# A change to a kernel

A Trainium2 kernel in raw Bass. Each change is traced through the code before it is run; then its result is given, and at the end why.

## The inputs

From the reference program:

~~~python
kernel_name = 'mk_flamingo_gated_d2_seqx_r4_74d05b'
~~~

The reference program's inputs, by name, type and shape:

~~~text
x: float32 [8, 256, 256]
ctx_512: float32 [8, 120, 128]
g_xattn: float32 [2]
g_ffn: float32 [2]
L0_xattn_Wq: float32 [256, 256]
L0_xattn_bq: float32 [256]
L0_xattn_Wk: float32 [128, 256]
L0_xattn_bk: float32 [256]
L0_xattn_Wv: float32 [128, 256]
L0_xattn_bv: float32 [256]
L0_ffn_gate_w: float32 [12, 256]
L0_ffn_expert_bias: float32 [12]
L0_ffn_w1: float32 [8, 512, 256]
L0_ffn_w2: float32 [8, 256, 512]
L1_xattn_Wq: float32 [256, 256]
L1_xattn_bq: float32 [256]
L1_xattn_Wk: float32 [128, 256]
L1_xattn_bk: float32 [256]
L1_xattn_Wv: float32 [128, 256]
L1_xattn_bv: float32 [256]
L1_xattn_Wo: float32 [256, 256]
L1_xattn_bo: float32 [256]
L1_ffn_weight: float32 [256, 256]
L1_ffn_bias: float32 [256]
~~~

## The kernel

This version passes the check below. Parts that the changes do not touch are left out, as marked.

~~~python
import itertools
from contextlib import ExitStack
import concourse.bass as bass
import numpy as np
from concourse import mybir
ALU = mybir.AluOpType
ACT = mybir.ActivationFunctionType
AX = mybir.AxisListType.X
F32, F32R, BF16, F16, I32 = (mybir.dt.float32, mybir.dt.float32r, mybir.dt.bfloat16, mybir.dt.float16,
                             mybir.dt.int32)
P = 128
B, S, D = 8, 256, 256
LK = 120
U = S // P
TILES = B * U
XP = D + 2
KP = LK + 12
VP = D + 12
C = D // P
E_ALL, E_FFN, FF = 12, 8, 512
# ... lines 21 to 26 left out
BLOCKS = 2 * TILES + E_FFN - 1
PAIRS = (BLOCKS + 1) // 2
Y_ROWS, ZEROS = 1 + 2 * TILES * P + 2 * P, 4 * CHUNK
HEADS, DK = 16, 16
NB = 4
# ... lines 32 to 57 left out
def build(nc, x, ctxT, wq0T, wk0, wv0, bq0, bk0, bv0, gateT, gbias, wmoe, wq1, wk1, wv1, wo1,
          bq1, bk1, bv1, bo1, wfT, bf, gains, c_ident, c_tri, c_count, c_token, c_head, out):
    ctx = ExitStack()
    with ctx:
        HB = B // 2 * LK
        def sb(name, shape, dt=F32, stack=ctx):
            return stack.enter_context(nc.sbuf_tensor(name, shape, dt))
        def sem(name):
            return ctx.enter_context(nc.semaphore(name))
        two = [ctx.enter_context(nc.psum_tensor(f"two{i}", [P, 1024], F32)) for i in range(4)]
        bank = [two[i // 2][:, i % 2 * 512:i % 2 * 512 + 512] for i in range(8)]
# ... lines 69 to 113 left out
        wq1_sb = sb("wq1_sb", [P, C, D])
        bo1_sb = sb("bo1_sb", [2, D])
# ... lines 116 to 127 left out
        before = sb("before", [P, E_FFN + 1, E_FFN + 1], F32, con)
# ... lines 129 to 135 left out
        lim2 = sb("lim2", [P, BLOCKS + 4], F32, con)
# ... lines 137 to 159 left out
        prob = sb("prob", [P, 2, U * LK], F32, att)
# ... lines 161 to 170 left out
        first = sb("first", [P, 2, E_FFN + 1], F32, rt)
# ... lines 172 to 182 left out
        onecol = sb("onecol", [P, TILES, BLOCKS, 2], F16, rt)
        tokcol = sb("tokcol", [P, TILES, BLOCKS, 2], F16, rt)
        cmp = sb("cmp", [P, BLOCKS + 4, 2 * E_FFN], F32, rt)
        blk = sb("blk", [P, BLOCKS + 4], F32, rt)
        blks = sb("blks", [P, 2, PAIRS], F32, rt)
        spare = sb("spare", [P, 2], F32, rt)
        second = sb("second", [P, BLOCKS], F32, rt)
        unused = sb("unused", [P, BLOCKS], F32, rt)
# ... lines 191 to 197 left out
        th = sb("th", [P, FF], F32, ex_)
        gate = sb("gate", [P, 2, FF], F32, ex_)
        gh = sb("gh", [P, 2, FF], F32R, ex_)
        gl = sb("gl", [P, 2, FF], F32R, ex_)
# ... lines 202 to 206 left out
        kpart = sb("kpart", [P, 2, C * LK])
        pad0 = sb("pad0", [P, 2 * XP - 2 * C * LK])
# ... lines 209 to 215 stand in the diff
        ql = sb("ql", [P, 2, C, S], F32R)
        xT2 = sb("xT2", [P, C, S])
# ... lines 218 to 226 left out
        xn_sb = sb("xn_sb", [P, TILES * D])
        one2 = sb("one2", [2, P], F32R)
# ... lines 229 to 237 stand in the diff
        mean3 = sb("mean3", [P, 2, U, 2])
        var3 = sb("var3", [P, 2, U])
# ... lines 240 to 246 stand in the diff
        rsum2 = sb("rsum2", [P, C, HEADS])
        att_o = sb("att_o", [P, C, U, P])
        oT = sb("oT", [P, C, S])
        amx = sb("amx", [P, B + 2])
# ... lines 251 to 260 left out
        sxn = sb("sxn", [P, P], F32R)
        zf = sb("zf", [P, 2, 2 * D], BF16)
# ... lines 263 to 270 stand in the diff
        (merge_pe, merge_act, merge_dve, kq_done, kq_ok, v0_done, v0_ok) = sems(
            "merge_pe merge_act merge_dve kq_done kq_ok v0_done v0_ok")
# ... lines 273 to 275 left out
        (xT_done, xT_copied, spread_ok, scores_done, max_done, exp_done, probT_done, probT_copied, pv_done, x1_done,
         gsum_done, gate_ok0, wvT_done, wvT_kept, wvg_done, vg_ok, var0_ok, rstd0_ok, var1_ok, rstd1_ok) = sems(
# ... lines 278 to 280 left out
        split_h, split_l = sems("split_h split_l")
        (pairs_ok, rank_done, dif_ok, ex_ok, onerow_ok, onerow_used, slots_done, slots_kept, blocks_kept, goals_kept, iota_ok, zeroed) = sems(
            "pairs_ok rank_done dif_ok ex_ok onerow_ok onerow_used slots_done slots_kept blocks_kept goals_kept iota_ok "
            "zeroed")
        (xq_ok, xgT_done, xh_ok, xl_ok, h_done, th_ok, gate_ok, g_done, gh_ok, gl_ok, y_done, y_kept) = sems(
            "xq_ok xgT_done xh_ok xl_ok h_done th_ok gate_ok g_done gh_ok gl_ok y_done y_kept")
        (x2_ok, st2_ok, var2_ok, rstd2_ok, xn2_ok, xt_done, xt_ok, q_done, q_ok, ql_ok, kp_ok, know_ok, v_ok,
         sel_ok, s_done, max_ok, nmx_ok, nt_done, nmT_ok, st_done, e_ok, pv_done2, vT_ok, w_done, o_ok, ot_done, oT_ok,
         bo_ok, bv_done, wo_done, x3_ok, var3_ok, rstd3_ok, xn3_ok, amax_ok, vT_last, xc3_last, rowmax_ok,
         y_first) = sems(
            "x2_ok st2_ok var2_ok rstd2_ok xn2_ok xt_done xt_ok q_done q_ok ql_ok kp_ok know_ok v_ok sel_ok "
            "s_done max_ok nmx_ok nt_done nmT_ok st_done e_ok pv_done2 vT_ok w_done o_ok ot_done oT_ok bo_ok bv_done wo_done "
            "x3_ok var3_ok rstd3_ok xn3_ok amax_ok vT_last xc3_last rowmax_ok "
            "y_first")
        (red_ok, red_done, scale_ok, scale2_ok, one2_ok, sxn_ok, wf8_ok, ym_ok, yf_ok, yt_ok, y8_done, y8T_ok, acc_done,
         zf_ok, of_ok) = sems(
# ... lines 297 to 331 left out
        X_LOADS = ((0, 1), (1, 4), (4, 6), (6, 8))
        def x_load(b):
            return next(k for k, (lo, hi) in enumerate(X_LOADS) if lo <= b < hi)
        def x_here(eng, b):
            lo, hi = X_LOADS[x_load(b)]
            eng.wait_ge(x_in[x_load(b)], 16 * (hi - lo))
# ... lines 338 to 372 left out
        def _(sp):
            xv = x.rearrange("(b p u) n -> p b u n", p=P, u=U)
            x4 = x_sb[:].rearrange("p (b u n) -> p b u n", b=B, u=U)[:, :, :, 0:D]
            sp.dma_start(ctxT_sb[:], ctxT).then_inc(ctx_in, 16)
            sp.dma_start(x4[:, 0], xv[:, 0]).then_inc(x_in[0], 16)
            sp.dma_start(gate_sb[:, :, 0:E_ALL], gateT).then_inc(gate_in, 16)
            sp.dma_start(gbias_sb[:], gbias.partition_broadcast(P)).then_inc(gate_in, 16)
            sp.wait_ge(wq_in, 32)
# ... lines 381 to 383 left out
            for m in range(LOADS):
# ... lines 385 to 392 left out
                if m == 0:
                    for b in range(4, B):
                        sp.dma_start(x4[:, b], xv[:, b]).then_inc(x_in[x_load(b)], 16)
                    for dst, src in late:
                        sp.dma_start(dst, src).then_inc(con_in, 16)
                    sp.dma_start(bv1_sb[:], bv1.rearrange("o (c p) -> p (o c)", p=P),
                                 allow_slow_non_contiguous=True).then_inc(con_in, 16)
            sp.dma_start(wf_sb[:], wfT).then_inc(wf_in, 16)
# ... lines 401 to 406 left out
            for dst, src in ((wq1_sb, wq1), (bq1_sb, bq1), (wo1_sb, wo1)):
                sp.dma_start(dst[:], src).then_inc(l1_in, 16)
            sp.dma_start(bo1_sb[:], bo1.partition_broadcast(2)).then_inc(l1_in, 16)
# ... lines 410 to 414 left out
            sp.wait_ge(y_done, BLOCKS)
            sp.dma_start(bf_sb[:], bf.partition_broadcast(3)).then_inc(wf_in, 16)
            for k in range(2):
                sp.wait_ge(y_stored[k], 16 * ((BLOCKS + 1 - k) // 2))
# ... lines 419 to 428 left out
        def _(pool):
            pool.dma_start(ident[:], c_ident).then_inc(id_in, 16)
            pool.dma_start(gains_sb[:], gains.partition_broadcast(P)).then_inc(cst_in, 16)
            pool.dma_start(tri[:], c_tri).then_inc(cst_in, 16)
            pool.dma_start(count[:], c_count).then_inc(cst_in, 16)
            pool.dma_start(token[:], c_token).then_inc(cst_in, 16)
            pool.dma_start(kmask[:], c_head).then_inc(cst_in, 16)
# ... lines 436 to 446 left out
            def root0(k):
                lo, hi = ROOTS0[k]
# ... lines 449 to 451 left out
                pool.tensor_tensor(std0[:, lo:hi, :], var0[:, lo:hi, :], rstd0[:, lo:hi, :], ALU.mult).then_inc(rstd0_ok, 1)
            def root1(k):
                lo, hi = ROOTS1[k]
# ... lines 455 to 460 left out
            def low(n):
                pool.wait_ge(split_h, n + 1)
                c = cols(n, CHUNK)
                pool.tensor_tensor(wl[:, c], wl[:, c].bitcast(F32), wh[:, c], ALU.subtract).then_inc(split_l, 1)
# ... lines 465 to 519 left out
            def split_keys(b):
# ... lines 521 to 523 left out
                pool.tensor_tensor(kpart[:, 1], kt1[:, cols(b, C * LK)], kpart[:, 0], ALU.subtract).then_inc(kp_ok, 1)
# ... lines 525 to 528 left out
            pool.wait_ge(goals_kept, 1)
            pool.wait_ge(zeroed, 16 * ZERO_LOADS)
            for n in range(BLOCKS):
# ... lines 532 to 540 stand in the diff
            pool.memset(vnow[:, :, :, DK + 1:2 * DK], 0.0)
            pool.memset(vnow[:, :, :, DK:DK + 1], 1.0)
            values_of(0)
# ... lines 544 to 551 left out
        def _(act):
            for dst, src in ((wk0_sb, wk0), (bk0_sb, bk0)):
                act.dma_start(dst[:], src).then_inc(wk_in, 16)
            for dst, src in ((wq0_sb, wq0T), (bq0_sb, bq0)):
                act.dma_start(dst[:], src).then_inc(wq_in, 16)
            act.dma_start(wv0_sb[:], wv0).then_inc(wv_in, 16)
            act.dma_start(bv0_sb[:], bv0.partition_broadcast(P)).then_inc(wv_in, 16)
# ... lines 559 to 561 left out
            def gains_of():
                act.wait_ge(cst_in, IN_CST)
# ... lines 564 to 579 left out
            def spread_std(b):
                if b == 0:
                    act.wait_ge(id_in, 16)
# ... lines 583 to 694 left out
            act.wait_ge(con_in, IN_CON)
# ... lines 696 to 716 left out
            def gh_of(i, k):
                wait(act, g_done, 2 * i + k + 1)
                wait(act, y_done, 2 * i + k - 1)
                nc.scalar.activation(gh[:, k, :], bank[4 + k][:], ACT.Copy).then_inc(gh_ok, 1)
            def keep_y(i, k):
                wait(act, y_done, 2 * i + k + 1)
                wait(act, y_stored[k], 16 * i)
                nc.scalar.activation(y_sb[:, k, :], bank[6 + k][:, 0:D], ACT.Copy).then_inc(y_kept, 1)
            def slot(i, k):
                if live(i, k, 4):
                    xh_of(*ahead_of(i, k, 4))
                if live(i, k, 5):
                    norm_of(*ahead_of(i, k, 5))
                if live(i, k, 3):
                    th_of(*ahead_of(i, k, 3))
                if live(i, k, 0):
                    keep_y(i, k)
                if live(i, k, 2):
                    gh_of(*ahead_of(i, k, 2))
            def pair(i):
                slot(i, 0)
                slot(i, 1)
# ... lines 739 to 755 left out
            def mask_keys(b):
                act.wait_ge(kp_ok, b + 1)
                wait(act, st_done, 2 * (b - 1))
                for k in range(2):
                    ins = nc.scalar.activation(know[:, b % 2, :, k, :], kpart[:].rearrange("p s (c k) -> p (s c) k", c=C),
                                               ACT.Copy, scale=kmask[:, k:k + 1])
                ins.then_inc(know_ok, 1)
            def copy_q(b):
                act.wait_ge(q_done, b + 1)
                wait(act, st_done, 2 * (b - 1))
                for m in range(C):
                    ins = nc.scalar.activation(qh[:, b % 2, m, :], query_bank(b)[:, m * S:(m + 1) * S], ACT.Identity,
                                               bias=bq1_sb[:, m:m + 1])
                ins.then_inc(q_ok, 1)
# ... lines 770 to 800 left out
            def scale_last():
                act.wait_ge(rstd3_ok, B)
                act.wait_ge(xc3_last, U)
                act.wait_ge(rowmax_ok, 1)
                for u in range(U):
# ... lines 806 to 829 stand in the diff
            copy_values(0, 0)
            norm2(2)
            for t in range(3, B + 2):
                if 0 <= t - 3:
                    copy_values(t - 3, 1)
                if t - 1 < B:
                    copy_xT2(t - 1)
                    mask_keys(t - 1)
# ... lines 838 to 845 left out
                if t - 1 < B:
                    copy_q(t - 1)
# ... lines 848 to 899 left out
            rescale(6)
            rescale(7)
# ... lines 902 to 907 stand in the diff
                for u in range(U):
                    ins = dve.bn_stats(stat_t[:, u, :], tile_of(b, u))
# ... lines 910 to 915 left out
            def stats0(b):
                x_here(dve, b)
                spreads(b, stat0, mean0)
                dve.tensor_reduce(var0[:, b, :], mean0[:, b, :, 1:3], AX, ALU.add).then_inc(var0_ok, 1)
            def sum_queries():
                dve.wait_ge(wq_in, 32)
# ... lines 922 to 929 left out
            def copy_biases():
                dve.wait_ge(merge_pe, BIASES)
                dve.tensor_copy(biases[:], bank[1][:, 0:C + 2]).then_inc(merge_dve, 1)
            def scale_values():
                dve.wait_ge(wv_in, 32)
# ... lines 935 to 937 left out
            def values_by_gate():
                dve.wait_ge(wvg_done, 1)
                own.mark(dve.tensor_scalar(bvg[:, D:VP], bank[4][:, E_ALL:2 * E_ALL], gain[:, 0:1], None, ALU.mult))
                dve.tensor_scalar(vg[:, D:VP], bank[4][:, 0:E_ALL], gain[:, 0:1], None, ALU.mult).then_inc(vg_ok, 1)
                own.settle()
# ... lines 943 to 945 left out
            def centre_gate():
                dve.wait_ge(gsum_done, 1)
                at = kq[:, :, 0:C * KP].rearrange("p b (c k) -> p b c k", k=KP)[:, :, :, LK:KP]
                total = bank[2][:, 0:E_ALL].unsqueeze(1).to_broadcast([P, B, E_ALL])
                for c in range(C):
                    own_gate = gate_sb[:, c, 0:E_ALL].unsqueeze(1).to_broadcast([P, B, E_ALL])
                    ins = dve.scalar_tensor_tensor(at[:, :, c, :], total, 2.0 / D, own_gate, ALU.mult, ALU.add)
                ins.then_inc(gate_ok0, 1)
            def max0_of(b):
                dve.wait_ge(scores_done, b + 1)
                wait(dve, exp_done, b - 1)
                at = bank[6 + b % 2][:, 0:U * KP].rearrange("p (u k) -> p u k", u=U)
# ... lines 958 to 964 left out
            def add_x1(b):
                dve.wait_ge(pv_done, b + 1)
                at = two[1][:].rearrange("p (u n) -> p u n", u=U)
# ... lines 968 to 972 left out
                for u in range(U):
                    ins = dve.scalar_tensor_tensor(tile_of(b, u), at[:, u, 0:D], rsum[:, u:u + 1], tile_of(b, u), ALU.mult,
# ... lines 975 to 982 left out
            def then(ins):
                own.mark(ins)
                own.settle()
            def wide(ap, n):
                return ap.unsqueeze(2).to_broadcast([P, ap.shape[1], n])
            def over(ap, n):
                return ap.unsqueeze(1).to_broadcast([P, n, ap.shape[1]])
            def logits_of(lo, hi):
                dve.wait_ge(gate_in, 32)
                dve.wait_ge(rstd1_ok, root_of(hi - 1, ROOTS1))
                t, n = slice(U * lo, U * hi), U * (hi - lo)
                then(dve.tensor_tensor(logits[:, t, :], logits[:, t, :], wide(x3[:, t, D], E_ALL), ALU.mult))
                then(dve.tensor_tensor(logits[:, t, :], logits[:, t, :], over(gbias_sb[:, 0:E_ALL], n), ALU.add))
            def highest(k, src):
                then(dve.tensor_reduce(top[:, k], src, AX, ALU.max))
            def mark_highest(k, src):
                then(dve.tensor_tensor(marked, src, wide(top[:, k], E_ALL), ALU.is_equal))
                then(dve.scalar_tensor_tensor(marked, marked, -64.0, over(count[:, 0:E_ALL], TILES), ALU.mult, ALU.add))
            def keep_first(k):
                then(dve.tensor_reduce(pick[:], marked, AX, ALU.min))
                then(dve.tensor_tensor(hot[:, k], marked, wide(pick[:], E_ALL), ALU.is_equal))
            def leave():
                then(dve.scalar_tensor_tensor(logits, hot[:, 0], -3.0e38, logits, ALU.mult, ALU.add))
            stats0(0)
# ... lines 1007 to 1018 stand in the diff
            dve.memset(before[:, E_FFN, E_FFN:E1], 1.0)
            dve.memset(part[:, 0, E_FFN:E1], -float(P))
            dve.memset(part[:, 1, E_FFN:E1], 0.0)
            dve.tensor_scalar(block0[:], count[:, 0:E_FFN], float(P), None, ALU.mult)
# ... lines 1023 to 1028 stand in the diff
            stats0(5)
            max0_of(1)
            stats0(6)
# ... lines 1032 to 1034 left out
            stats0(7)
# ... lines 1036 to 1072 left out
            dve.tensor_tensor(dif[:], top[:, 1, :], top[:, 0, :], ALU.subtract).then_inc(dif_ok, 1)
# ... lines 1074 to 1084 left out
            dve.tensor_tensor(place[:], ranks, over(block0[:], TILES), ALU.add)
            then(dve.tensor_tensor(ahead[:], part[:].unsqueeze(2).to_broadcast([P, 2, E1, E1]),
                                   before[:].unsqueeze(1).to_broadcast([P, 2, E1, E1]), ALU.mult))
            then(dve.tensor_reduce(first[:], ahead[:], AX, ALU.add))
            dve.tensor_tensor(move1[:], first[:, 0, 0:E_FFN], to_1[:], ALU.add)
            then(dve.scalar_tensor_tensor(move2[:], first[:, 1, 0:E_FFN], first[:, 0, E_FFN:E1], first[:, 0, 0:E_FFN], ALU.add,
                                          ALU.subtract))
            dve.scalar_tensor_tensor(over1[:], ranks, float(P), over(move1[:], TILES), ALU.is_ge, ALU.mult)
            then(dve.scalar_tensor_tensor(over2[:], ranks, 2.0 * P, over(move2[:], TILES), ALU.is_ge, ALU.mult))
# ... lines 1094 to 1100 left out
            then(dve.scalar_tensor_tensor(row[:].rearrange("p t k -> p (t k)"), up[:], -BLOCK_UP, pos[:], ALU.add,
                                          ALU.subtract))
# ... lines 1103 to 1105 left out
            then(dve.tensor_tensor(onecol[:], cols_are[:].unsqueeze(1).to_broadcast([P, TILES, BLOCKS, 2]),
                                   by_two(col[:], TILES, BLOCKS), ALU.is_equal))
            then(dve.tensor_tensor(tokcol[:], onecol[:], by_two(token16[:], TILES, BLOCKS), ALU.mult))
# ... lines 1109 to 1111 left out
                                  by_two(row[:, 4 * n:4 * n + 4], 4, P), ALU.is_equal).then_inc(onerow_ok, 1)
            dve.wait_ge(xn_stored, 16 * B)
            dve.tensor_scalar(spare[:], token[:, 0:2], 2.0 * TILES * P + 1.0, None, ALU.add)
# ... lines 1115 to 1125 stand in the diff
                ins = dve.scalar_tensor_tensor(blk_i[:] if k == 2 else blks[:, k, :], blk[:, n:n + BLOCKS:2],
                                               float(E_FFN ** (k + 1)), blks[:, k - 1, :] if k else blk[:, 0:BLOCKS:2],
                                               ALU.mult, ALU.add)
# ... lines 1129 to 1131 left out
            dve.tensor_scalar(second[:], bank[3][:, 0:BLOCKS], 0.0, float(TILES * P), ALU.is_lt, ALU.mult)
            for k in range(2):
                ins = dve.tensor_scalar(unused[:, k::2], bank[3][:, k:BLOCKS:2], 0.0, spare[:, k:k + 1], ALU.is_equal, ALU.mult)
# ... lines 1135 to 1139 left out
            def low(n):
                dve.wait_ge(split_h, n + 1)
                c = cols(n, CHUNK)
                own.mark(dve.tensor_tensor(wl[:, c], wl[:, c].bitcast(F32), wh[:, c], ALU.subtract))
            for n in range(POOL_LOWS, CHUNKS):
                low(n)
            def weights(part):
# ... lines 1147 to 1152 left out
                elif part == 1:
                    then(dve.tensor_scalar(cw[:], wval[:].rearrange("p k t -> p (k t)"), gain[:, 1:2], 0.5, ALU.mult, ALU.mult))
                    then(dve.tensor_tensor(wgt[:], wgt[:], wval[:], ALU.subtract))
# ... lines 1156 to 1167 left out
            def xl_of(i, k):
                wait(dve, xh_ok, 2 * i + k + 1)
                dve.tensor_tensor(xl[:, k, :], bank[k][:, 0:D], xh[:, k, :], ALU.subtract).then_inc(xl_ok, 1)
# ... lines 1171 to 1174 left out
            def gl_of(i, k):
                wait(dve, gh_ok, 2 * i + k + 1)
                dve.tensor_tensor(gl[:, k, :], bank[4 + k][:], gh[:, k, :], ALU.subtract).then_inc(gl_ok, 1)
            def slot(i, k):
                if live(i, k, 4):
                    xl_of(*ahead_of(i, k, 4))
                if live(i, k, 3):
                    gate_of(*ahead_of(i, k, 3))
                if live(i, k, 2):
                    gl_of(*ahead_of(i, k, 2))
            def pair(i):
                slot(i, 0)
                slot(i, 1)
            def quantise_wf(n):
# ... lines 1189 to 1194 left out
                dve.scalar_tensor_tensor(wf8[:], wfe[:].bitcast(F32), LEAST, wf_sb[:], ALU.max,
                                         ALU.subtract).then_inc(wf8_ok, 1)
            def pair_xz(i):
                for k in range(2):
                    slot(i, k)
# ... lines 1200 to 1203 left out
            dve.wait_ge(wf_in, 16)
            dve.tensor_reduce(red[:, 1:2], wf_sb[:], AX, ALU.max, apply_absolute_value=True).then_inc(red_ok, 1)
            gate_of(0, 0)
            slot(-1, 0)
            dve.wait_ge(red_done, 1)
            own.mark(dve.tensor_reduce(red[:, 3:4], bank[7][:, 0:P], AX, ALU.max))
            slot(-1, 1)
            for n, (i, k) in enumerate(((0, 0), (0, 1), (1, 0), (1, 1), (2, 0), (2, 1))):
                slot(i, k)
                if n < 3:
                    weights(n)
                elif n == 3:
                    scale_of_wf()
                else:
# ... lines 1218 to 1224 stand in the diff
                if b == 0:
                    dve.wait_ge(y_first, 16)
# ... lines 1227 to 1248 left out
            def low_q(b):
                dve.wait_ge(q_ok, b + 1)
                for m in range(C):
                    ins = dve.scalar_tensor_tensor(ql[:, b % 2, m, :], query_bank(b)[:, m * S:(m + 1) * S], bq1_sb[:, m:m + 1],
                                                   qh[:, b % 2, m, :], ALU.add, ALU.subtract)
                ins.then_inc(ql_ok, 1)
            def maxima(b, u, p):
                dve.wait_ge(s_done, 2 * b + u + 1)
                src = ring(ring_of_scores(b, u) + p)[:].rearrange("p (j n) -> p j n", j=2)[:, :, 0:HG * LK]
                dve.tensor_reduce(nm[:, u, 2 * HG * p:2 * HG * (p + 1)].rearrange("p (j h) -> p j h", j=2),
                                  src.rearrange("p j (h k) -> p j h k", k=LK), AX, ALU.max, negate=True).then_inc(max_ok, 1)
            def split_max(b):
                dve.wait_ge(max_ok, 4 * b + 4)
                wait(dve, nt_done, b)
                at = nmx[:].rearrange("p u (j i) -> p (u j) i", i=2 * DK)
                src = nm[:].rearrange("p u (j i) -> p (u j) i", i=HG)
                then(dve.tensor_copy(at[:, :, 0:2 * HG:2].bitcast(F32R), src))
                dve.tensor_tensor(at[:, :, 1:2 * HG:2], src, at[:, :, 0:2 * HG:2], ALU.subtract).then_inc(nmx_ok, 1)
            def divide(b, r):
                dve.wait_ge(w_done, 2 * b + r + 1)
                wait(dve, ot_done, 2 * (b - 1) + r + 1)
                at = turned(b, r).rearrange("p (h d) -> p h d", d=2 * DK)
                then(dve.reciprocal(rsum2[:, r, :], at[:, :, DK]))
                dve.tensor_tensor(att_o[:, r].rearrange("p u (h d) -> p (u h) d", d=DK), at[:, :, 0:DK],
                                  wide(rsum2[:, r, :], DK), ALU.mult).then_inc(o_ok, 1)
# ... lines 1274 to 1296 left out
            def largest_of(b):
                dve.wait_ge(xn3_ok, b + 1)
                dve.tensor_reduce(amx[:, b:b + 1], xn_sb[:, cols(b, U * D)], AX, ALU.max,
                                  apply_absolute_value=True).then_inc(amax_ok, 1)
# ... lines 1301 to 1304 left out
            def largest_of_last():
# ... lines 1306 to 1312 left out
                dve.tensor_tensor(amx[:, B - 1:B + 1], rowmax[:], rstd3[:, (B - 1) % 2, :], ALU.mult).then_inc(amax_ok, 1)
            def split_bf():
                dve.wait_ge(wf_in, 32)
# ... lines 1316 to 1341 stand in the diff
            split_max(0)
            for u in range(U):
                combine(1, u)
                stats2(1, u)
            spread2(1)
            dve.tensor_scalar(sxn[:], ident[:], 0.0, None, ALU.mult)
            dve.tensor_scalar(bfn[:].rearrange("p (k n) -> p k n", k=U), over(ident[:], U), 0.0, None, ALU.mult)
            dve.wait_ge(bv_done, 1)
            then(dve.scalar_tensor_tensor(bon[:], bank[1][0:2, 0:D], -1.0, bo1_sb[:], ALU.mult, ALU.subtract))
            then(dve.tensor_copy(boh[:], bon[:]))
            dve.scalar_tensor_tensor(bo2[:], boh[:].bitcast(F32), ident[0:2, 1:2], bon[:], ALU.mult,
                                     ALU.subtract).then_inc(bo_ok, 1)
            for t in range(2, B + 1):
                if t < B:
                    combine(t, 0)
# ... lines 1357 to 1369 left out
                maxima(t - 1, 0, 0)
                maxima(t - 1, 0, 1)
                divide(t - 2, 0)
                maxima(t - 1, 1, 0)
                divide(t - 2, 1)
                maxima(t - 1, 1, 1)
# ... lines 1376 to 1389 left out
            dve.wait_ge(amax_ok, B + 1)
            dve.tensor_reduce(red[:, 0:1], amx[:], AX, ALU.max, apply_absolute_value=True).then_inc(red_ok, 1)
# ... lines 1392 to 1412 left out
            dve.scalar_tensor_tensor(sxn[0:3, :], sxh[:].bitcast(F32), ident[0:3, 2:3], sxp[:], ALU.mult,
                                     ALU.subtract).then_inc(sxn_ok, 1)
# ... lines 1415 to 1440 left out
        def _(pe):
            def transpose_wk():
                pe.wait_ge(id_in, 16)
                pe.wait_ge(wk_in, 32)
# ... lines 1445 to 1447 left out
            def transpose_x0(b):
                if b == 0:
                    pe.wait_ge(id_in, 16)
                x_here(pe, b)
                wait(pe, xT_copied, b)
                for c in range(C):
                    for u in range(U):
                        k = (2 * b + u) * XP + c * P
# ... lines 1456 to 1461 stand in the diff
                              skip_group_check=True)
            def merge():
# ... lines 1464 to 1481 left out
            def keys_by_query(n):
# ... lines 1483 to 1486 left out
                elif n >= 4:
# ... lines 1488 to 1491 left out
                pe.matmul(keys_bank(n), w, ctxT_sb[:, h * HB:(h + 1) * HB], start=True, stop=True,
                          skip_group_check=True).then_inc(kq_done, 1)
            def gate_sums():
                pe.wait_ge(gate_in, 32)
# ... lines 1496 to 1500 left out
            def transpose_wv():
                pe.wait_ge(wv_in, 32)
# ... lines 1503 to 1506 left out
            def values_gate():
                pe.wait_ge(gate_ok0, 1)
                pe.wait_ge(wvT_kept, 1)
                for k in range(2):
                    for c in range(C):
                        ins = pe.matmul(bank[4][:, k * E_ALL:(k + 1) * E_ALL], wvT[:, k, c, :],
                                        kq[:, 0, c * KP + LK:(c + 1) * KP], start=c == 0, stop=c == C - 1,
                                        skip_group_check=True)
                ins.then_inc(wvg_done, 1)
            def values0(b):
# ... lines 1517 to 1524 left out
                pe.matmul(dst, ctxT_sb[:, cols(b, LK)], vg[:], start=True, stop=True,
                          skip_group_check=True).then_inc(v0_done, 1)
            def scores0(b):
# ... lines 1528 to 1532 left out
                for u in range(U):
                    dst = bank[6 + b % 2][:, u * KP:(u + 1) * KP]
                    for c in range(C):
                        pe.matmul(dst, xT[:, b, c, u, :], kq[:, b, cols(c, KP)], start=c == 0, stop=False,
                                  skip_group_check=True)
                    ins = pe.matmul(dst[:, 0:LK], spread0[:, b % 2, u, :], kq[:, b, C * KP:C * KP + LK], start=False,
                                    stop=True, skip_group_check=True)
                ins.then_inc(scores_done, 1)
            def transpose_prob(b):
                pe.wait_ge(exp_done, b + 1)
                wait(pe, probT_copied, b)
                for u in range(U):
                    ins = pe.transpose(bank[0][0:LK, u * P:(u + 1) * P], prob[:, b % 2, u * LK:(u + 1) * LK], ident[:])
# ... lines 1546 to 1556 left out
            def products1(lo, hi):
                for n, (what, m, h) in list(enumerate(P1))[lo:hi]:
                    wait(pe, p1_act, n - 3)
                    if n == 0:
                        pe.wait_ge(con_in, IN_CON)
                        pe.wait_ge(exp_done, B)
                    elif n == 1:
                        pe.wait_ge(v0_ok, B)
                    elif n == 3:
                        pe.wait_ge(probT_copied, B)
                    if what == "kt1":
                        ins = pe.matmul(p1_bank(n)[:, 0:HB], wk1_sb[:, m * P:(m + 1) * P], ctxT_sb[:, h * HB:(h + 1) * HB],
                                        start=True, stop=True)
                    else:
                        ins = pe.matmul(p1_bank(n)[0:LK, 0:D], ctxT_sb[:, m * LK:(m + 1) * LK], wv1_sb[:], start=True,
                                        stop=True)
                    ins.then_inc(p1_mm, 1)
# ... lines 1574 to 1580 stand in the diff
            merge()
            merge_biases()
            keys_by_query(0)
# ... lines 1584 to 1655 left out
            def experts(i):
                e = pe.value_load(blk_i[0:1, cols(i, 1)], min_val=0, max_val=E_FFN ** 4 - 1)
                return [e // E_FFN ** k % E_FFN * WE for k in range(4)]
# ... lines 1659 to 1666 left out
            def y_part(k, e, n):
# ... lines 1668 to 1672 left out
                if n == 3 * FC - 1:
                    ins.then_inc(y_done, 1)
# ... lines 1675 to 1699 left out
            def mix(i, k, e_y, e_h):
                y, h, x, g = live(i, k, 0), live(i, k, 3), live(i, k, 4), live(i, k, 2)
                (hi, hk), (xi, xk), (gi, gk) = ahead_of(i, k, 3), ahead_of(i, k, 4), ahead_of(i, k, 2)
                if x:
                    wait_x(xi, xk)
                    for c in range(C):
                        x_part(xk, c)
                if h:
                    wait_h(hi, hk)
                for n in range(3 * C):
                    if h:
                        h_part(hk, e_h, n)
                    if y:
                        if n == 0:
                            wait_y(i, k)
                        y_part(k, e_y, 2 * n)
                        y_part(k, e_y, 2 * n + 1)
                if g:
                    wait_g(gi, gk)
                    for c in range(FC):
                        g_part(gk, c)
            def pair(i):
                e = experts(i)
                for k in range(2):
                    mix(i, k, e[k], e[2 + k])
            mix(-2, 0, None, None)
            mix(-2, 1, None, e0[0])
            mix(-1, 0, None, e0[1])
            whole(1, 1, 7)
            mix(-1, 1, None, e1[0])
            for i in range(3):
                pair(i)
            def transpose_x(b):
                pe.wait_ge(xn2_ok, b + 1)
                wait(pe, vT_ok, 2 * (b - 1))
                for c in range(C):
                    for u in range(U):
# ... lines 1737 to 1745 stand in the diff
                wait(pe, oT_ok, min(b, B - 2))
                for u in range(U):
                    ins = pe.transpose(bank[0][:, u * P:(u + 1) * P], nmx[:, u, :], ident[:])
                ins.then_inc(nt_done, 1)
            def queries(b, m):
                pe.wait_ge(xt_ok, b + 1)
                wait(pe, o_ok, 2 * (b - 1))
                for c in range(C):
                    ins = pe.matmul(query_bank(b)[:, m * S:(m + 1) * S], wq1_sb[:, c, m * P:(m + 1) * P], xT2[:, c, :],
                                    start=(c == 0), stop=(c == C - 1))
                if m == C - 1:
                    ins.then_inc(q_done, 1)
            def scores(b, u):
# ... lines 1759 to 1763 left out
                for c in range(C):
                    for i, (q, part) in enumerate(((qh, 0), (qh, 1), (ql, 0))):
                        for j in range(NB):
                            g = slice(32 * j, 32 * j + 32)
                            at = j % 2 * 512 + c * 2 * LK
                            ins = pe.matmul(ring(n + j // 2)[:, at:at + 2 * LK], q[g, b % 2, c, u * P:(u + 1) * P],
                                            know[g, b % 2, part * C + c].rearrange("p k n -> p (k n)"),
                                            start=(i == 0), stop=(i == 2), skip_group_check=True)
                ins.then_inc(s_done, 1)
            def products_by_key(b, r, k, i, tiles):
                for j in range(2 * tiles.start, 2 * tiles.stop):
                    g = slice(32 * j, 32 * j + 32)
                    at = j % 2 * 512 + k * S
                    w, a = ((know[g, b % 2, r, k, :], qh[g, b % 2, r, :]),
                            (know[g, b % 2, C + r, k, :], qh[g, b % 2, r, :]),
                            (know[g, b % 2, r, k, :], ql[g, b % 2, r, :]),
                            (sel[g, 2 * r + k, :], nmT[g, :]))[i]
# ... lines 1781 to 1824 left out
            def transpose_o(b, r):
# ... lines 1826 to 1828 left out
                elif b == B - 1:
# ... lines 1830 to 1833 left out
            def start_projection(b):
                pe.matmul(projected(b), one2[:], bo2[:].unsqueeze(1).to_broadcast([2, U, D]), start=True, stop=False,
                          skip_group_check=True)
            def project_half(b, u, c, last):
                ins = pe.matmul(projected(b)[:, u * D:(u + 1) * D], oT[:, c, u * P:(u + 1) * P], wo1_sb[:, c, :],
                                start=False, stop=last, skip_group_check=True)
# ... lines 1840 to 1846 left out
                    start_projection(b)
                for c in range(C):
                    project_half(b, u, c, u == U - 1 and c == C - 1)
# ... lines 1850 to 1861 stand in the diff
            scores(0, 0)
            for c in range(C):
# ... lines 1864 to 1879 stand in the diff
            queries(1, 1)
            values(0, 0, 0)
            scores(1, 0)
            values(0, 0, 1)
            for t in range(2, B):
# ... lines 1885 to 1896 left out
                queries(t, 0)
                transpose_max(t - 1)
                queries(t, 1)
# ... lines 1900 to 1940 left out
            for r in range(C):
                pe.wait_ge(oT_ok, B + r)
                for u in range(U):
                    ins = pe.matmul(last_rows(u), oT[:, r, u * P:(u + 1) * P], wo1_sb[:, r, :], start=False, stop=r == C - 1,
                                    skip_group_check=True)
# ... lines 1946 to 2033 left out
~~~

## The check

Each version is built for the chip and then run in the instruction-level simulator with its race detector on. The run must end, and the outputs must be finite and agree with the reference within bounds. A version can fail by a data race, a semaphore race, a deadlock, NaN or inf, wrong values, a read of memory that it has not written, or a refusal by the build. The simulator fills memory that was never written with NaN and refuses most reads of bytes that still belong to an earlier tile. The race detector takes semaphore waits and drains, with what follows from them, as order. Queue order serves between TensorE's matmuls and transposes, except in the row-tile case below; on another engine it does not order a compute instruction's write after an earlier compute instruction's read, whatever the distance. It also counts as data races, when nothing orders them, two engines on one PSUM bank and 32-partition quadrant, reads included; two matmuls from different row tiles of one tiling mode into one bank and quadrant; and two Pool instructions in which different Q7 cores both read or both write the same 16 partitions, the cores being counted from each operand's start partition. A wait on an engine's compute instruction covers its earlier compute instructions. Most reads of SBUF or PSUM bytes last written under another tensor's name are refused, padding included.

## Change 1, to the kernel above

~~~diff
--- before.py
+++ after.py
@@ -209,7 +209,13 @@
         know = sb("know", [P, 2, 2 * C, 2, LK], F32R)
         pad1 = sb("pad1", [P, 6 * D + FF - 8 * C * LK])
         qh = sb("qh", [P, 2, C, S], F32R)
-        pad2 = sb("pad2", [P, 4 * FF + 2 * D])
+        pad2 = sb("pad2", [P, FF])
+        sel = sb("sel", [P, NB, LK], F32R)
+        pad3 = sb("pad3", [P, 2 * FF - NB * LK])
+        nmx = sb("nmx", [P, U, P])
+        own_col = sb("own_col", [P, NB, NB])
+        own_head = sb("own_head", [P, NB])
+        pad4 = sb("pad4", [P, FF - U * P - NB * NB - NB + 2 * D])
         yg0 = sb("yg0", [P, 2, U, D], F32, y0s)
         y0s.close()
         xq2 = sb("xq2", [P, 2, U, D])
@@ -229,9 +235,6 @@
         bon = sb("bon", [2, D])
         boh = sb("boh", [2, D], F32R)
         bo2 = sb("bo2", [2, D], F32R)
-        own_col = sb("own_col", [P, NB, NB])
-        own_head = sb("own_head", [P, NB])
-        sel = sb("sel", [P, NB, LK], F32R)
         vnow = sb("vnow", [LK, 3, HEADS, 2 * DK])
         yg = sb("yg", [P, 2, 2, U, D])
         stat3 = sb("stat3", [P, U, 6])
@@ -240,7 +243,6 @@
         less3 = sb("less3", [P, 2, U])
         rstd3 = sb("rstd3", [P, 2, U])
         nm = sb("nm", [P, U, HEADS])
-        nmx = sb("nmx", [P, U, P])
         nmT = sb("nmT", [P, S], F32R)
         pT = sb("pT", [LK, C, 2, 4 * S])
         vT = sb("vT", [P, C, 2 * S])
@@ -263,8 +265,8 @@
         of = sb("of", [P, 4, 2 * D])
         def sems(names):
             return [sem(name) for name in names.split()]
-        (ctx_in, gate_in, con_in, wk_in, wq_in, wv_in, id_in, cst_in, wf_in, l1_in) = sems(
-            "ctx_in gate_in con_in wk_in wq_in wv_in id_in cst_in wf_in l1_in")
+        (ctx_in, gate_in, con_in, wk_in, wq_in, wv_in, id_in, cst_in, wf_in, l1_in, warm_ok) = sems(
+            "ctx_in gate_in con_in wk_in wq_in wv_in id_in cst_in wf_in l1_in warm_ok")
         (set_up, gain_ok, act_tick, dve_tick, pool_tick, dve_own, pool_own) = sems(
             "set_up gain_ok act_tick dve_tick pool_tick dve_own pool_own")
         p1_mm, p1_act = sems("p1_mm p1_act")
@@ -532,9 +534,9 @@
                 if n + AHEAD < BLOCKS:
                     gather(n + AHEAD)
                 scatter(n)
-                if n == BLOCKS - 7:
+                if n == BLOCKS - 11:
                     root2(0)
-                elif n == BLOCKS - 3:
+                elif n == BLOCKS - 5:
                     pool.wait_ge(xq_ok, BLOCKS)
                     split_keys(0)
             pool.wait_ge(y_done, BLOCKS)
@@ -806,24 +808,28 @@
                     t = cols(2 * (B - 1) + u, D)
                     ins = nc.scalar.activation(xn_sb[:, t], xn_sb[:, t], ACT.Copy, scale=rstd3[:, (B - 1) % 2, u:u + 1])
                 ins.then_inc(xn3_ok, 1)
-            with act.Fori(1, PAIRS - 3) as i:
+            with act.Fori(1, PAIRS - 5) as i:
                 pair(i)
+            slot(PAIRS - 5, 0)
             norm2(0)
-            pair(PAIRS - 3)
+            slot(PAIRS - 5, 1)
+            pair(PAIRS - 4)
+            slot(PAIRS - 3, 0)
             copy_xT2(0)
+            slot(PAIRS - 3, 1)
             slot(PAIRS - 2, 0)
             act.wait_ge(l1_in, 16 * 4)
+            copy_q(0)
             mask_keys(0)
             slot(PAIRS - 2, 1)
-            copy_q(0)
             pair(PAIRS - 1)
+            mask_keys(1)
             nc.scalar.activation(one2[:], ones[0:2, :], ACT.Copy).then_inc(one2_ok, 1)
             copy_max(0)
             exp_of(0, 0, 0)
             exp_of(0, 0, 1)
             exp_of(0, 1, 0)
             norm2(1)
-            mask_keys(1)
             exp_of(0, 1, 1)
             copy_xT2(1)
             copy_q(1)
@@ -902,6 +908,7 @@
         @block.vector
         def _(dve):
             own = Chain(dve, dve_own, dve_tick)
+            dve.memset(prob[:], 1.0).then_inc(warm_ok, 1)
             def tile_of(b, u):
                 return x_tile(2 * b + u)
             def spreads(b, stat_t, mean_t):
@@ -1007,12 +1014,6 @@
             sum_queries()
             centre_queries()
             scale_values()
-            copy_biases()
-            centre_gate()
-            stats0(1)
-            stats0(2)
-            stats0(3)
-            values_by_gate()
             dve.wait_ge(cst_in, IN_CST)
             E1 = E_FFN + 1
             then(dve.tensor_tensor(before[:], over(count[:, 0:E1], E1), wide(count[:, 0:E1], E1), ALU.is_lt))
@@ -1023,6 +1024,12 @@
             dve.tensor_scalar(to_1[:], count[:, 0:E_FFN], -float(P), float(P * (E_FFN - 1)), ALU.mult, ALU.add)
             for k, lim in enumerate((lim1, lim2)):
                 dve.tensor_scalar(lim[:], count[:, 0:BLOCKS + 4], -float(E_FFN + k), float(P), ALU.add, ALU.mult)
+            copy_biases()
+            centre_gate()
+            stats0(1)
+            stats0(2)
+            stats0(3)
+            values_by_gate()
             max0_of(0)
             stats0(4)
             copy_v0(0)
@@ -1115,11 +1122,11 @@
             n, E2 = BLOCKS + 4, 2 * E_FFN - 1
             dve.scalar_tensor_tensor(cmp[:, :, 0:E_FFN - 1], over(first[:, 0, 1:E_FFN], n), 0.0, wide(lim1[:], E_FFN - 1),
                                      ALU.add, ALU.is_le)
-            then(dve.scalar_tensor_tensor(cmp[:, :, E_FFN - 1:E2], over(first[:, 1, 0:E_FFN], n), first[:, 0, E_FFN:E1],
-                                          wide(lim2[:], E_FFN), ALU.add, ALU.is_le))
             dve.wait_ge(slots_done, 1)
             dve.tensor_reduce(slot_i[:], bank[3][:, 0:BLOCKS].unsqueeze(2), AX, ALU.max,
                               apply_absolute_value=True).then_inc(slots_kept, 1)
+            then(dve.scalar_tensor_tensor(cmp[:, :, E_FFN - 1:E2], over(first[:, 1, 0:E_FFN], n), first[:, 0, E_FFN:E1],
+                                          wide(lim2[:], E_FFN), ALU.add, ALU.is_le))
             then(dve.tensor_reduce(blk[:], cmp[:], AX, ALU.add))
             then(dve.scalar_tensor_tensor(blk[:], cmp[:, :, E_FFN - 1], -float(E_FFN), blk[:], ALU.mult, ALU.add))
             for k, n in enumerate((1, 3, 4)):
@@ -1218,7 +1225,7 @@
                     quantise_wf(n - 4)
             with dve.Fori(3, B + 3) as i:
                 pair_xz(i)
-            with dve.Fori(B + 3, PAIRS - 6) as i:
+            with dve.Fori(B + 3, PAIRS - 8) as i:
                 pair(i)
             def combine(b, u):
                 t = x_tile(2 * b + u)
@@ -1316,26 +1323,28 @@
                 then(dve.tensor_scalar(bfp[:], bf_sb[:], red[0:3, 7:8], None, ALU.mult))
                 then(dve.tensor_copy(bfh[:], bfp[:]))
                 dve.scalar_tensor_tensor(bfn[0:3, :], bfh[:].bitcast(F32), ident[0:3, 1:2], bfp[:], ALU.mult, ALU.subtract)
-            pair(PAIRS - 6)
             for u in range(U):
-                slot(PAIRS - 5, u)
+                slot(PAIRS - 8, u)
                 combine(0, u)
-            slot(PAIRS - 4, 0)
+            slot(PAIRS - 7, 0)
             stats2(0, 0)
             stats2(0, 1)
-            slot(PAIRS - 4, 1)
+            slot(PAIRS - 7, 1)
             spread2(0)
-            for i in range(PAIRS - 3, PAIRS):
+            with dve.Fori(PAIRS - 6, PAIRS - 3) as i:
                 pair(i)
+            pair(PAIRS - 3)
+            slot(PAIRS - 2, 0)
+            dve.wait_ge(l1_in, 16 * 4)
             low_q(0)
-            dve.wait_ge(l1_in, 16 * 4)
-            dve.wait_ge(y_done, BLOCKS)
+            dve.wait_ge(y_done, BLOCKS - 1)
             dve.memset(nmx[:], 0.0)
-            dve.memset(amx[:, B + 1:B + 2], 1e-12).then_inc(amax_ok, 1)
             heads = ident[:].rearrange("p (j i k) -> p j i k", j=NB, k=2)[:, :, 0:NB, :]
             then(dve.tensor_reduce(own_col[:], heads, AX, ALU.add))
             then(dve.tensor_reduce(own_head[:], own_col[:].rearrange("p j i -> p i j"), AX, ALU.add))
             dve.tensor_copy(sel[:], wide(own_head[:], LK)).then_inc(sel_ok, 1)
+            dve.wait_ge(y_done, BLOCKS)
+            dve.memset(amx[:, B + 1:B + 2], 1e-12).then_inc(amax_ok, 1)
             for u in range(U):
                 for p in range(2):
                     maxima(0, u, p)
@@ -1456,6 +1465,12 @@
                         ins = pe.transpose(bank[5][:, c * S + u * P:c * S + u * P + P], x_sb[:, k:k + P], ident[:])
                 ins.then_inc(xT_done, 1)
             def warm(n):
+                if n == 0:
+                    pe.wait_ge(warm_ok, 1)
+                    for _ in range(4):
+                        pe.matmul(bank[7][:, 0:HB], prob[:, 0, 0:P], prob[:].rearrange("p b n -> p (b n)")[:, 0:HB], start=True,
+                                  stop=True, skip_group_check=True)
+                    return
                 pe.wait_ge(ctx_in, 16)
                 for _ in range(n):
                     pe.matmul(bank[7][:, 0:HB], ctxT_sb[:, 0:P], ctxT_sb[:, 0:HB], start=True, stop=True,
@@ -1574,7 +1589,8 @@
             def busy(dst, n):
                 for _ in range(n):
                     pe.matmul(dst, wh[:, 0:P], wh[:, 0:CHUNK], start=True, stop=True, skip_group_check=True)
-            warm(1)
+            warm(0)
+            warm(2)
             transpose_x0(0)
             transpose_wk()
             warm(1)
@@ -1737,9 +1753,9 @@
                         ins = pe.transpose(rows_bank(b)[:, c * S + u * P:c * S + u * P + P],
                                            xq2[:, b % 2, u, c * P:(c + 1) * P], ident[:])
                 ins.then_inc(xt_done, 1)
-            def unread(n, width, at=2):
+            def unread(n, width, at=2, lo=0):
                 for _ in range(n):
-                    pe.matmul(bank[at][:, 0:width], wq1_sb[:, 0, 0:P], wq1_sb[:].rearrange("p c n -> p (c n)")[:, 0:width],
+                    pe.matmul(bank[at][:, lo:lo + width], wq1_sb[:, 0, 0:P], wq1_sb[:].rearrange("p c n -> p (c n)")[:, 0:width],
                               start=True, stop=True)
             def transpose_max(b):
                 pe.wait_ge(nmx_ok, b + 1)
@@ -1850,12 +1866,14 @@
             with pe.Fori(3, PAIRS - 3) as i:
                 pair(i)
             pe.wait_ge(l1_in, 16 * 4)
-            pair(PAIRS - 3)
+            e = experts(PAIRS - 3)
+            mix(PAIRS - 3, 0, e[0], e[2])
             transpose_x(0)
+            mix(PAIRS - 3, 1, e[1], e[3])
+            queries(0, 0)
+            queries(0, 1)
             e = experts(PAIRS - 2)
             mix(PAIRS - 2, 0, e[0], None)
-            queries(0, 0)
-            queries(0, 1)
             mix(PAIRS - 2, 1, e[1], None)
             e = experts(PAIRS - 1)
             mix(PAIRS - 1, 0, e[0], None)
@@ -1864,16 +1882,22 @@
                 ins = pe.matmul(bank[1][0:2, 0:D], bv1_sb[:, c:c + 1].to_broadcast([P, 2]), wo1_sb[:, c, :], start=c == 0,
                                 stop=c == C - 1)
             ins.then_inc(bv_done, 1)
+            unread(1, C * D, 0)
             pe.wait_ge(y_kept, BLOCKS)
             scores(0, 1)
-            unread(2, C * D, 0)
+            unread(3, C * D, 0)
             pe.wait_ge(sel_ok, 1)
             scores_by_key(0, 0)
+            unread(2, D, 1, D)
             transpose_max(0)
+            unread(2, D, 1, D)
             less_maxima(0, 0)
+            unread(4, D, 1, D)
             scores_by_key(0, 1)
             less_maxima(0, 1)
+            unread(6, D, 1, D)
             transpose_x(1)
+            unread(2, D, 1, D)
             pe.wait_ge(bo_ok, 1)
             pe.wait_ge(one2_ok, 1)
             queries(1, 0)
~~~

### Trace

Step 1. The hunks in order.
- Buffers: `sel`, `nmx`, `own_col`, `own_head` move into the span of the old `pad2`.
- Semaphore `warm_ok` is added.
- Pool: `root2(0)` moves from n = BLOCKS - 7 to BLOCKS - 11, `split_keys(0)` from BLOCKS - 3 to BLOCKS - 5.
- ACT: `norm2(0)`, `copy_xT2(0)`, `copy_q(0)` and `mask_keys(1)` move earlier.
- DVE: memset of `prob`; `copy_biases` to `values_by_gate` move after the constants; `slot_i` is reduced before the second `cmp` half; combine(0), stats2(0) and the `nmx`/`sel` set-up move earlier.
- PE: `warm(0)` reads `prob`, writes bank 7; `unread` gains `lo`; `transpose_x(0)` and `queries(0, ·)` move earlier; new `unread` calls write banks 0 and 1.

Step 2. Buffer sizes. BLOCKS = 32 + 8 - 1 = 39 and PAIRS = 20. Old `pad2` is 4·512 + 512 = 2560 words. New: 512 + 480 + 544 + 256 + 16 + 4 + 748 = 2560. So `yg0` and what follows in that stack keep about the same places.

Step 3. What lies under them? `qh` (1024 words) has the size of `gate`, and 4·FF + 2·D fits `gh`, `gl` and two rows of y. On that reading `sel` lies in `gh[:, 1]`, and `nmx`, `own_col`, `own_head` in `gl[:, 1]`. The last k = 1 block is 37. Its PE reads end with y_done = 38, and DVE has `dve.wait_ge(y_done, BLOCKS - 1)` = 38 before `dve.memset(nmx[:], 0.0)`. Block 38 uses k = 0 only. The same PE completion also covers ACT's write of `gh[:, 1]`, which PE had read. The lines fixing the left-out offsets are not shown, but the printed sizes agree.

Step 4. Does DVE lose a slot? Half-slot index 2i + k: the loop takes pair 11, then slots 24 to 27 singly, pairs 14 to 16, pair 17 and slot 36. Slot 36 does `gl_of` block 38. Slots 37 to 39 look ahead to blocks 39 and over, which do not exist, so nothing is dropped.

Step 5. Can the earlier Pool work deadlock? `root2(0)` at n = 28 needs DVE's `spread2(0)` after slot 27, whose `xl_of` takes block 31. In the old order the Pool stood at n = 32 while DVE needed block 37, so AHEAD is at least 5, and gather(31) is issued by n = 26. `split_keys(0)` at n = 34 waits xq_ok = 39; gather(38) is out by n = 33. ACT's `norm2(0)` comes after slot 30, behind the Pool's scatter(28). No cycle appears. The place that raises `y_first` is left out.

Step 6. `copy_q(0)` writes `qh[:, 0]`, over `gate[:, 0]`, whose last reader is PE's g_part of block 38 in mix(18, 0). ACT's slot(18, 0) runs `gh_of(19, 0)` first, which waits g_done = 39. That wait closes it.

Step 7. `transpose_x(0)` and `queries(0, ·)` now run before mix(18, 0). The bodies of `rows_bank` and `query_bank` are left out, so whether their banks are free by then cannot be decided here. `mask_keys(1)` now follows pair(19), whose `keep_y` waits y_done = 39, so the reads of the block buffers under `know[:, 1]` are done. It needs kp_ok = 2; should the Pool run root2(1) first, DVE reaches `spread2(1)` without any ACT work past that point, so no cycle is visible.

Step 8. `warm(0)`: `prob` has 2·240 = 480 columns and HB = 480. The memset covers all of it, `warm_ok` orders the read, and bank 7 takes a 480-wide output within 512. ACT's later write to `prob` follows scores_done from PE, after these matmuls. The lines on what shares the `att` space at the start are left out.

Step 9. `slot_i` is reduced before the second `cmp` half. The first half is unmarked, and `then` marks the later instruction on the same engine, which covers earlier ones. `blk` is reduced only afterwards. The set-up block moved ahead of `copy_biases` takes its `dve.wait_ge(cst_in, IN_CST)` along.

Step 10. The `unread` calls in bank 1. The call `unread(2, D, 1, D)` writes `bank[1][:, 256:512]`, on all 128 partitions. PE has just written `bank[1][0:2, 0:D]` and incremented `bv_done`. Its reader is DVE: `dve.wait_ge(bv_done, 1)`, then `bon` from `bank[1][0:2, 0:D]`. Are the columns disjoint? Yes, 0 to 255 against 256 to 511, so the values survive. `bank[1]` is `two[0][:, 512:1024]`, 512 fp32 = 2 KiB, one physical bank. Both accesses touch quadrant 0 (partitions 0 to 31).

Step 11. Is there an order between them? The Trainium skill's PSUM page states that two engines on one bank and quadrant collide even at disjoint columns, and that the guard must be by bank and quadrant rather than address. On DVE the `bon` read comes after split_max(0), combine(1), stats2(1) and spread2(1). On PE the bank 1 calls follow `sel_ok`, then `transpose_max(0)` (nmx_ok, raised in split_max(0), before `bon`), then `less_maxima`, then `transpose_x(1)` (xn2_ok = 2, which rests on spread2(1), still before `bon`). The one wait that covers the read is `pe.wait_ge(bo_ok, 1)`, raised by the `bo2` instruction after `bon`.

Step 12. All five bank 1 calls stand before that wait, the last, `unread(2, D, 1, D)`, directly before it. In the other direction, DVE's waits before `bon` are `bv_done`, those of maxima and split_max (s_done, max_ok, nt_done at 0), and those of combine and stats for batch 1. The visible ones do not name a completion of these calls: s_done for scores(0, 1) comes before them. For the last call, PE passes xn2_ok after spread2(1), just as DVE goes on to `bon`, so the two can overlap. The old code had `unread(2, C * D, 0)` here, in bank 0, with no reader of bank 1 involved.

Step 13. The bank 0 calls come before `transpose_max(0)` overwrites bank 0 in PE order. Their other possible readers go through `rows_bank` or `query_bank`, whose bodies are not printed.

Step 14. Weighing. The moved buffers, slots and waits hold where the lines are visible. The bank 1 `unread` matmuls against DVE's `bon` read are two engines on one bank and quadrant with no wait either way. The detector counts this as a data race whatever the columns. Forecast: the version fails by a data race in PSUM bank 1; a hang or wrong values are less likely.

Verdict before the run: it fails with a data race (chance of passing: 8 in 100).

### Result

The version failed with a data race.

~~~text
PsumBankConflict: PSUM bank conflict (core 0): DVE READ(two0) and the earlier PE WRITE(two0) both use PSUM bank 1, partitions 0-31, and nothing orders them: the earlier instruction is PE instruction #1304 and engine DVE is only synchronized with PE instructions through #1259.
Prior Instruction I-4623 :  PE Matmult out=[dt.float32@two0_set+768:[[1024, 128], [1, 256]]] in=[dt.float32@wq1_sb_set:[[512, 128], [1, 256]], dt.float32@wq1_sb_set:[[512, 128], [1, 128]]] start_tensor_calc=True stop_tensor_calc=True tile_size=(128, 128) tile_position=(0, 0) 
Current Instruction I-2306 : DVE TensorScalarPtr wait:S[bv_done]>=1 out=[dt.float32@bon_set:[[256, 2], [1, 256]]] in=[dt.float32@two0_set+512:[[1024, 2], [1, 256]], -1, dt.float32@bo1_sb_set:[[256, 2], [1, 256]]] op0=AluOpType.mult reverse0=False op1=AluOpType.subtract reverse1=False apply_transpose=False is_tensor_scalar_addr=False is_scalar_tensor_tensor=True is_tensor_tensor_scan=False negate_second_output=False  update:S[dve_own]++1
~~~

## Trying a fix

Steps 10 to 12 found it. PE #1304 is an `unread(2, D, 1, D)` write at two0+768; I-2306 reads `two0_set+512` for `bon`, synchronized only through #1259. Reading bank 1 before raising `sel_ok` puts DVE's read before all five fillers and keeps them in place.

~~~diff
--- before.py
+++ after.py
@@ -1343,4 +1343,9 @@
             then(dve.tensor_reduce(own_col[:], heads, AX, ALU.add))
             then(dve.tensor_reduce(own_head[:], own_col[:].rearrange("p j i -> p i j"), AX, ALU.add))
+            dve.wait_ge(bv_done, 1)
+            then(dve.scalar_tensor_tensor(bon[:], bank[1][0:2, 0:D], -1.0, bo1_sb[:], ALU.mult, ALU.subtract))
+            then(dve.tensor_copy(boh[:], bon[:]))
+            dve.scalar_tensor_tensor(bo2[:], boh[:].bitcast(F32), ident[0:2, 1:2], bon[:], ALU.mult,
+                                     ALU.subtract).then_inc(bo_ok, 1)
             dve.tensor_copy(sel[:], wide(own_head[:], LK)).then_inc(sel_ok, 1)
             dve.wait_ge(y_done, BLOCKS)
@@ -1356,9 +1361,4 @@
             dve.tensor_scalar(sxn[:], ident[:], 0.0, None, ALU.mult)
             dve.tensor_scalar(bfn[:].rearrange("p (k n) -> p k n", k=U), over(ident[:], U), 0.0, None, ALU.mult)
-            dve.wait_ge(bv_done, 1)
-            then(dve.scalar_tensor_tensor(bon[:], bank[1][0:2, 0:D], -1.0, bo1_sb[:], ALU.mult, ALU.subtract))
-            then(dve.tensor_copy(boh[:], bon[:]))
-            dve.scalar_tensor_tensor(bo2[:], boh[:].bitcast(F32), ident[0:2, 1:2], bon[:], ALU.mult,
-                                     ALU.subtract).then_inc(bo_ok, 1)
             for t in range(2, B + 1):
                 if t < B:
~~~

PE waits `sel_ok` before every bank 1 filler, and that wait now covers the `bon` read. PE raises `bv_done` before it waits `sel_ok`, so no cycle is visible; `l1_in` is already waited. The remaining risks are the earlier writes of `bon`, `boh` and `bo2` over memory whose former use is left out, though the adjacent old `sel` was written near here, and another bank conflict that this one hid. Chance of passing: 77 in 100.

The patched version passed the check.

The run confirms that the patch cures the fault: `sel_ok` now covers the `bon` read, with all fillers kept; the patched version was not run on a chip. The try calls #1304 "an `unread(2, D, 1, D)` write", but the calls with counts 4 and 6 write the same bytes, and counted on from #1259, the last matmul of `scores(0, 1)`, it is the fourth matmul of `unread(4, D, 1, D)`. Given up is part of the early `sel` set-up: its copy now waits `bv_done`, behind block 38. `boh` and `bo2` could have stayed below.

## Why change 1 failed

The rule, in the message and in the Trainium skill's PSUM page, is that two engines need order per bank and quadrant, not per address. Before the change no printed `unread` call between `sel_ok` and `bo_ok` wrote bank 1, so the late read met none. On a chip an overlap raises `PSUM_COLLISION` and can give wrong read data, which here would enter the output bias; not run.

The trace in hindsight. The forecast was right, by the real cause. Steps 10 to 12 decided it: the same bank and quadrant, the waits before `bon`, and five calls ahead of `bo_ok`.

Two side remarks need mending. Step 2 says that "what follows in that stack" keeps its place. If that means the buffers that `sb` places by default, it holds, roughly, only as far as `bo2`: by the printed sizes `vnow` and what is placed after it lie about 500 words lower, and what comes after the old `nmx` about 750 words lower. Step 12: "The old code had `unread(2, C * D, 0)` here". That call stood before `sel_ok`; the old code printed no `unread` between `sel_ok` and `bo_ok`.

The recounted numbers hold: 2560 words, slots 24 to 27 and 36, y_done 38 and 39, xn2_ok 2. Steps 3, 5, 7, 8 and 13 rested partly on left-out lines (offsets, `AHEAD`, `rows_bank`, `query_bank`, the `att` space). The patched version kept those hunks but for the place of the `sel` copy and passed, which settles their doubts for the check. No second fault showed.

To carry over. When filler matmuls are added into a PSUM bank that another engine still reads or writes, check that a wait or drain orders the two, by bank and 32-partition quadrant, even if the columns are disjoint. A wait on a semaphore that the reader's engine raises before the read does not cover it.
